# A change to a kernel

A Trainium2 kernel in raw Bass. Each change is traced through the code before it is run; then its result is given, and at the end why.

## The inputs

From the reference program:

~~~python
kernel_name = 'mk_seq_preln_d2_jaxref_r8_5db1d4'
~~~

The reference program's inputs, by name, type and shape:

~~~text
L0_attn_x: float32 [4, 512, 256]
L0_attn_Wq: float32 [256, 256]
L0_attn_bq: float32 [256]
L0_attn_Wkv: float32 [32, 256]
L0_attn_bkv: float32 [32]
L0_ffn_gate_w: float32 [2, 256]
L0_ffn_w_gate: float32 [2, 1024, 256]
L0_ffn_w_up: float32 [2, 1024, 256]
L0_ffn_w_down: float32 [2, 256, 1024]
L1_attn_W_xproj: float32 [48, 256]
L1_attn_W_dt: float32 [256, 32]
L1_attn_b_dt: float32 [256]
L1_attn_A_log: float32 [256, 8]
L1_attn_D_param: float32 [256]
L1_ffn_gate_w: float32 [64, 256]
L1_ffn_w_gate: float32 [64, 256, 176]
L1_ffn_w_up: float32 [64, 256, 176]
L1_ffn_w_down: float32 [64, 176, 256]
L1_ffn_sh_gate: float32 [352, 256]
L1_ffn_sh_up: float32 [352, 256]
L1_ffn_sh_down: float32 [256, 352]
~~~

## The kernel

This version passes the check below. Parts that the changes do not touch are left out, as marked.

~~~python
from contextlib import ExitStack
import concourse.bass as bass
from concourse import mybir
F32 = mybir.dt.float32
U32 = mybir.dt.uint32
I32 = mybir.dt.int32
ALU = mybir.AluOpType
ACT = mybir.ActivationFunctionType
AX = mybir.AxisListType.X
P = 128
B, L, D = 4, 512, 256
N = B * L
J = L // P
K = D // P
H, HD = 16, 16
QKV = D + 2 * HD
# ... lines 17 to 21 left out
NS = 8
R = D // 8
GROUP = 2
GROUPS = K * NS // GROUP
PER_CHUNK = GROUPS // K
HS_RING = 3
E, CAP, TOPK, F1 = 64, 64, 6, 176
# ... lines 29 to 33 left out
ROW_RING = 8
FSH = 2 * F1
SH_ROWS = [128, 128, FSH - 256]
XW = D + E
EMPTY = E * CAP
# ... lines 39 to 41 left out
YO_RING = 4
TILES = B * J
EPS = 1e-5
HALF_EXPONENT = 0x5F3759DF
# ... lines 46 to 52 stand in the diff
SOFT_ADD = (6.48052540348 ** 2 * SOFT_SCALE ** 2, 9.75099189671 ** 2 * SOFT_SCALE ** 2)
SF, ZS = 6, 5
GT = 4
TOP = 2 * J + 6
ROUNDS = CAP // 8
# ... lines 58 to 69 left out
def wait_from_one(eng, sem, count):
    if not isinstance(count, int) or count > 0:
        eng.wait_ge(sem, count)
def wait_apart(eng, passed, *waits):
    for sem, value in waits:
        wait_from_one(eng, sem, value)
    if any(not isinstance(v, int) for _, v in waits):
        eng.sem_inc(passed, 1)
def build(nc, x, wq_t, bq, wkv_t, bkv, gate0, wg0_t, wu0_t, wd0_t, wx_t, wdt_t, b_dt, a_log, d_par,
          gate1_t, wgu1, wd1, shg_t, shu_t, shd_t, out):
    with ExitStack() as ctx:
        def sb(name, shape, dt=F32):
            return ctx.enter_context(nc.sbuf_tensor(name, shape, dt))
        def ps(name):
            return ctx.enter_context(nc.psum_tensor(name, [P, 512], F32))
        def sem(name):
            return ctx.enter_context(nc.semaphore(name))
        x_res = sb("x_res", [P, B * J, D])
        ident = sb("ident", [P, P])
        before_me = sb("before_me", [P, P])
        ones = sb("ones", [P, P])
# ... lines 91 to 96 left out
        w_qkv = sb("w_qkv", [P, K, QKV])
# ... lines 98 to 103 left out
        in_front, start = {}, 0
# ... lines 105 to 130 left out
        w_g1 = sb("w_g1", [P, K, E])
        w_sh = sb("w_sh", [P, K, 2, FSH])
# ... lines 133 to 139 left out
        xn_attn_t = xn_t.rearrange("p (k j t) -> p k j t", k=K, j=J)
# ... lines 141 to 145 left out
        mix = in_front["mix"].rearrange("p (j d) -> p j d", j=J)
        rt = sb("rt", [P, 13, 2 * J])
        rt_ex = sb("rt_ex", [1, B, S0], I32)
        slot_idx = sb("slot_idx", [P, B, J], U32)
        slot_w = sb("slot_w", [P, B, J])
        xs_end = front_sizes["front_t"] + 2 * J * D
        xs = [mem.rearrange("p (s d) -> p s d", s=S0) for mem in (in_front["xs"], front_area[:, xs_end - S0 * D:xs_end])]
        sig = sb("sig", [P, 2, 512])
        xf = sb("xf", [P, J, XW])
# ... lines 155 to 165 stand in the diff
        delta = in_scan["delta"].rearrange("p (c l) -> p c l", c=K)
        d_a = in_scan["d_a"].rearrange("p (i n l) -> p i n l", i=2, n=GROUP)
        hs = in_scan["hs"].rearrange("p (i n l) -> p i n l", i=HS_RING, n=GROUP)
# ... lines 169 to 173 left out
        sc = sb("sc", [P, J, E])
# ... lines 175 to 205 left out
        gate_ps = [ps("gate_ps0"), ps("gate_ps1")]
        up_ps = [ps("up_ps0"), ps("up_ps1")]
        turn_ps = [ps("turn_ps0"), ps("turn_ps1")]
        ssm_ps = ps("ssm_ps")
        misc_ps = ps("misc_ps")
        y_ps = [ssm_ps, misc_ps]
        banks = (*gate_ps, *up_ps, *turn_ps, ssm_ps, misc_ps)
        sum_ps = {i: banks[i // 2][:, 0:D] for i in range(0, TILES, 2)}
        sorted_dram = [nc.dram_tensor(f"sorted_dram{b}", (SLOTS, D), F32).ap() for b in range(B)]
        ysorted_dram = nc.dram_tensor("ysorted_dram", (SLOTS, D), F32).ap()
        bc_dram = nc.dram_tensor("bc_dram", (2 * NS, L), F32).ap()
# ... lines 217 to 219 left out
        x_loaded = [sem(f"x_loaded{b}") for b in range(B)]
        w_attn_loaded = sem("w_attn_loaded")
# ... lines 222 to 228 left out
        sorted_clear = [sem(f"sorted_clear{b}") for b in range(B)]
        turn_filled = sem("turn_filled")
        turn_moved = sem("turn_moved")
        misc_filled = sem("misc_filled")
        misc_moved = sem("misc_moved")
# ... lines 234 to 236 left out
        gu_used = sem("gu_used")
        tanh_ready = sem("tanh_ready")
        silu_steps = sem("silu_steps")
        y_copied = sem("y_copied")
        ln_steps = [sem(f"ln_steps{i}") for i in range(4)]
        attn_steps = sem("attn_steps")
# ... lines 243 to 245 left out
        rows_sorted = sem("rows_sorted")
        sorted_loaded = sem("sorted_loaded")
        ys_stored = sem("ys_stored")
# ... lines 249 to 255 stand in the diff
        du_ready = sem("du_ready")
        diag_ready = sem("diag_ready")
        da_ready = sem("da_ready")
        dbu_ready = sem("dbu_ready")
        scanned = sem("scanned")
        hc_ready = sem("hc_ready")
        group_summed = sem("group_summed")
        y_moved = sem("y_moved")
# ... lines 264 to 269 stand in the diff
        table_stored = sem("table_stored")
        parts_clear = sem("parts_clear")
        out_stored = sem("out_stored")
# ... lines 273 to 276 left out
        xgt_ready = sem("xgt_ready")
# ... lines 278 to 290 left out
        passed = {e: sem(f"passed_{e}") for e in ("sp", "pool", "pe", "dve")}
# ... lines 292 to 310 left out
        streams = [("F", "ffn_in"), ("F", "ffn", 0), ("N", "ssm_norm"), ("F", "ffn", 1), ("G", "gates_in"), ("F", "ffn", 2),
                   ("B", "ssm_in"), ("B", "ssm_proj"), ("G", "gates"),
                   ("B", "ssm_exp"), ("F", "ffn", 3), ("B", "ssm_delta"), ("B", "ssm_a", 0), ("B", "ssm_a", 1), ("F", "ffn", 4),
                   ("G", "places"), ("B", "ssm", 0), ("B", "ssm_sum", 0), ("B", "ssm_a", 2), ("F", "ffn", 5), ("B", "ssm", 1),
                   ("G", "rounds", 0), ("B", "ssm_sum", 1), ("B", "ssm_a", 3), ("F", "ffn", 6), ("B", "ssm", 2),
                   ("B", "ssm_sum", 2), ("B", "ssm_a", 4), ("G", "rounds", 1), ("F", "ffn", 7), ("B", "ssm", 3), ("F", "ffn_load"),
                   ("B", "ssm_sum", 3), ("B", "move_sum", 0), ("B", "ssm_a", 5), ("F", "ffn", 8), ("B", "ssm", 4),
                   ("G", "rounds", 2), ("B", "ssm_a", 6), ("F", "ffn", 9), ("B", "ssm_sum", 4), ("B", "ssm", 5),
                   ("F", "ffn_end"), ("W", "weights_ahead"), ("B", "ssm_a", 7),
                   ("G", "shared_mm", 0), ("B", "ssm_sum", 5), ("G", "shared", 0), ("B", "ssm", 6), ("G", "shared_mm", 1),
                   ("B", "ssm_sum", 6), ("G", "shared", 1), ("G", "shared_mm", 2), ("B", "ssm", 7),
# ... lines 322 to 329 stand in the diff
            stages = []
            for side, name, *part in streams:
                at = batch[side]
                if not there[side]:
                    continue
                if name == "ffn":
                    stages += hidden(at, *part)
                elif name == "ffn_end":
                    stages += hidden_end(at)
                elif name != "ffn_load":
                    stages.append((name, at, *part))
                elif at + 1 < B:
                    stages.append((name, at + 1))
            return stages
        order = [*first, *(stage for b in range(B) for stage in turn_of(b)),
                 *((name, B - 1, *part) for name, *part in last)]
        order = [(*stage, 0)[0:3] for stage in order]
        TURNS = dict(attn_turn=2, attn_qkv=1, ffn_in=3, ffn_h=1, ssm_in=2, ssm_out=2, gates_in=2, places=1, tables=1)
# ... lines 348 to 353 stand in the diff
                    if name not in mine and name in uses:
                        ring.next(uses[name])
                if name in stages:
                    stages[name](batch, s)
        def run_pairs(part):
            for p in range(PAIRS):
                part(p)
        block = ctx.enter_context(nc.Block())
        @block.sync
        def _(sp):
            _, misc, _, _ = rings()
            def row(v, n):
                return v.rearrange("(o n) -> o n", o=1).broadcast_to([P, n])
            xv = x.rearrange("(t p) d -> p t d", p=P)
# ... lines 368 to 375 stand in the diff
                sp.dma_start(x_res[:, b * J:(b + 1) * J, :], xv[:, b * J:(b + 1) * J, :]).then_inc(x_loaded[b], 16)
            for e in range(2):
                for g, w in ((0, wg0_t), (1, wu0_t)):
# ... lines 379 to 386 left out
            sp.dma_start(w_g1[:], gate1_t.rearrange("(k p) n -> p k n", p=P)).then_inc(w_tail_loaded, 16)
            for g, w in ((0, shg_t), (1, shu_t)):
                sp.dma_start(w_sh[:, :, g, :], w.rearrange("(k p) f -> p k f", p=P)).then_inc(w_tail_loaded, 16)
            sp.dma_start(w_shd[:, 0:2, :], shd_t[0:256, :].rearrange("(c p) d -> p c d", p=P)).then_inc(w_tail_loaded, 16)
            sp.dma_start(w_shd[0:SH_ROWS[2], 2, :], shd_t[256:FSH, :]).then_inc(w_tail_loaded, 16)
            def ffn_load(b, _):
                wait_apart(sp, passed["sp"], (rows_sorted, (B if b % 2 else b + 1) * 16 * J))
                if b >= 2:
                    wait_apart(sp, passed["sp"], (x_after_ffn, (b - 1) * J))
                sp.dma_start(xs[b % 2], sorted_dram[b].rearrange("(s p) d -> p s d", p=P)).then_inc(sorted_loaded, 16)
            def ffn_out(b, _):
                wait_from_one(sp, yt_loaded, b * 16 * J)
                rows = ysorted_dram.rearrange("(s p) d -> p s d", p=P)
                for first, last in ((0, S0 - 1), (S0 - 1, S0)):
                    sp.wait_ge(y_copied, b * S0 + last)
                    sp.dma_start(rows[:, first:last, :], xs[b % 2][:, first:last, :]).then_inc(ys_stored, 16)
            def ssm_proj(b, _):
                _, use = misc.next(1 + K)
# ... lines 405 to 417 stand in the diff
                             xf[:]).then_inc(table_stored, 16)
            def ssm_exp(b, _):
                for j in range(J):
                    sp.dma_start(part_of[b * J + j].rearrange("p (r d) -> p r d", r=TOPK),
                                 zeros[:, 0:D].unsqueeze(1).broadcast_to([P, TOPK, D])).then_inc(parts_clear, 16)
            def weights(p):
                if p < AHEAD_IN_BIG:
# ... lines 425 to 430 stand in the diff
                    sp.wait_ge(hc_ready, B * GROUPS)
                else:
                    sp.wait_ge(down1_filled, p - RING + 1)
                sp.dma_start(gu1[p % RING], wgu1[p, :, :, :]).then_inc(pair_loaded[p % RING], 16)
                for c, rows in enumerate(F_ROWS):
                    sp.dma_start(dn1[p % RING][c], wd1[p, c * P:c * P + rows, :]).then_inc(pair_loaded[p % RING], 16)
# ... lines 437 to 454 left out
        def _(pool):
            nc.gpsimd.memset(zeros[:], 0.0).then_inc(pool_consts, 1)
            nc.gpsimd.memset(ones[:], 1.0).then_inc(pool_consts, 1)
# ... lines 458 to 495 left out
            def tables(b, _):
                pool.wait_ge(ids_steps, 6)
                pool.wait_ge(scratch_clear, 16)
                pool.wait_ge(table_stored, 16 * B)
# ... lines 500 to 510 left out
        def _(pe):
            turn, misc, gu, _ = rings()
            expert_of, gu_use, h_use = {}, {}, {}
            def transposes(blocks, *ready):
                slot, use = turn.next()
                wait_apart(pe, passed["pe"], (turn_moved, use - 1), *ready)
                for col, rows, width, src in blocks:
                    mm = pe.transpose(turn_ps[slot][0:width, col:col + rows], src, ident[0:rows, 0:rows])
                mm.then_inc(turn_filled, 1)
            def turn_tiles(src, tiles):
                for j0 in range(0, tiles, 2):
                    transposes([((jj * K + k) * P, P, P, src[:, j0 + jj, k * P:(k + 1) * P])
                                for jj in range(min(2, tiles - j0)) for k in range(K)])
                pe.wait_ge(turn_moved, turn.so_far())
            def attn_turn(b, _):
                if b == 0:
                    pe.wait_ge(pool_consts, 10)
                    pe.wait_ge(w_attn_loaded, 16 * 5)
                pe.wait_ge(ln_steps[0], (b + 1) * LN)
                turn_tiles(xn_a[b], J)
            def attn_qkv(b, j):
# ... lines 532 to 540 stand in the diff
                wait_from_one(pe, misc_moved, use)
                pe.matmul(misc_ps[:, 0:J], before_me[:], rt[:, 6, 0:J], start=True, stop=True)
                pe.matmul(misc_ps[:, J:2 * J], ones[:], rt[:, 6, 0:J], start=True, stop=True).then_inc(misc_filled, 1)
            def ffn_in(b, _):
                if b == 0:
                    pe.wait_ge(w_ffn_loaded, 16 * 6)
                wait_apart(pe, passed["pe"], (route_steps, (b + 1) * RT))
# ... lines 548 to 551 left out
            def ffn(b, s):
                j, half = s // HALF, s % HALF
                slot, use = gu.next()
                gu_use[b, s] = use
                wait_from_one(pe, gu_used, gu.free_at)
                for g, bank in ((0, gate_ps[slot]), (1, up_ps[slot])):
                    for k in range(K):
                        mm = pe.matmul(bank[:], xs_t[:, k, j, :],
                                       gu0[:, expert_of[b, j], k, g, half * 512:(half + 1) * 512],
                                       start=(k == 0), stop=(k == K - 1))
                mm.then_inc(gu_filled, 1)
            def ffn_h(b, s):
                pe.wait_ge(gu_used, gu_use[b, s] + 1)
                h_use[b, s] = turn.so_far()
                transposes([(c * P, P, P, h0[:, s % 2, c * P:(c + 1) * P]) for c in range(4)])
            def ffn_down(b, j):
                _, use = misc.next()
                pe.wait_ge(turn_moved, h_use[b, j * HALF + HALF - 1] + 1)
                wait_apart(pe, passed["pe"], (misc_moved, use))
                for half in range(HALF):
                    for c in range(4):
                        mm = pe.matmul(misc_ps[:, 0:D], h0_t[:, half, c * P:(c + 1) * P],
                                       dn0[:, expert_of[b, j], half * 4 + c, :],
                                       start=(half == 0 and c == 0), stop=(half == HALF - 1 and c == 3))
                mm.then_inc(misc_filled, 1)
# ... lines 577 to 580 left out
            def ssm_proj(b, _):
                _, use = misc.next()
                pe.wait_ge(misc_moved, use)
                for k in range(K):
                    mm = pe.matmul(misc_ps[0:R + 2 * NS, :], w_x[:, k, :], y_fm[:, k, :],
                                   start=(k == 0), stop=(k == K - 1))
                mm.then_inc(misc_filled, 1)
                for c in range(K):
                    _, use = misc.next()
                    pe.wait_ge(misc_moved, use)
                    pe.matmul(misc_ps[:], w_dt[:, c * P:(c + 1) * P], x_dbl[0:R, :], start=True, stop=True
                              ).then_inc(misc_filled, 1)
            def ssm_sum(b, g):
# ... lines 594 to 599 left out
                pe.wait_ge(hc_ready, b * GROUPS + g + 1)
                for n in range(GROUP):
                    mm = pe.matmul(ssm_ps[:], ident[:], hs[:, g % HS_RING, n, :], start=False,
                                   stop=(g % PER_CHUNK == PER_CHUNK - 1 and n == GROUP - 1))
                mm.then_inc(group_summed, 1)
            def ssm_out(b, _):
                pe.wait_ge(y_moved, (b + 1) * K)
                for j0 in range(0, J, 2):
                    transposes([((jj * K + c) * P, P, P, y_fm[:, c, (j0 + jj) * P:(j0 + jj + 1) * P])
                                for jj in range(2) for c in range(K)])
# ... lines 610 to 612 left out
                turn_tiles(xf, J)
            def gates(b, _):
                _, use = misc.next()
# ... lines 616 to 622 stand in the diff
                transposes([(q * P, P, P, placed[:, q * P:(q + 1) * P]) for q in range(2)], (top_steps, (b + 1) * TOP))
            def shared_mm(b, m):
                rows = SH_ROWS[m]
                slot, use = gu.next(2 if m == 2 else 1)
# ... lines 627 to 633 stand in the diff
                if m == 2:
                    shared_used[b] = gu.so_far()
            shared_used = {}
            def shared_out(b, h):
# ... lines 638 to 649 stand in the diff
                pe.wait_ge(turn_moved, turn.so_far())
            run(pe, dict(attn_turn=attn_turn, attn_qkv=attn_qkv, route_slots=route_slots, ffn_in=ffn_in, ffn=ffn, ffn_h=ffn_h,
                         ffn_down=ffn_down, ssm_in=ssm_in, ssm_proj=ssm_proj, ssm_sum=ssm_sum,
                         ssm_out=ssm_out, gates_in=gates_in, gates=gates, places=places, shared_mm=shared_mm, shared_out=shared_out, tables=tables))
            def turn_rows(p):
                slot = p % ROW_RING
                pe.wait_ge(xg_loaded[slot], 16 * (p // ROW_RING + 1))
                wait_from_one(pe, xgt_ready, p)
                for k in range(K):
                    mm = pe.transpose(turn_ps[0][:, k * P:(k + 1) * P], xg[slot][:, k * P:(k + 1) * P], ident[:])
                mm.then_inc(xg_turned, 1)
            def gate_up1(p):
# ... lines 662 to 664 left out
                for k in range(K):
                    for e in range(2):
                        mm = pe.matmul(gate_ps[p % 2][e * CAP:(e + 1) * CAP, 0:FSH],
                                       xg_t[:, p % 2, k, e * CAP:(e + 1) * CAP], gu1[p % RING][:, e * K + k, :],
                                       start=(k == 0), stop=(k == K - 1))
                mm.then_inc(gu1_filled, 1)
            def turn_h1(p):
                pe.wait_ge(h1_ready, p + 1)
                wait_from_one(pe, h1t_ready, p)
                for c, rows in enumerate(F_ROWS):
                    mm = pe.transpose(turn_ps[1][0:rows, c * P:(c + 1) * P], h1[:, p % 2, c * P:c * P + rows], ident[:])
                mm.then_inc(h1_turned, 1)
            def down1(p):
# ... lines 678 to 680 left out
                for c, rows in enumerate(F_ROWS):
                    for e in range(2):
                        mm = pe.matmul(y_ps[par][e * CAP:(e + 1) * CAP, 0:D],
                                       h1_t[0:rows, par, c, e * CAP:(e + 1) * CAP],
                                       dn1[p % RING][c][:, e * D:(e + 1) * D], start=(c == 0), stop=(c == 1))
                mm.then_inc(down1_filled, 1)
            def pair(p):
                gate_up1(p)
                if p + 1 < PAIRS:
                    turn_rows(p + 1)
                if p >= 1:
                    turn_h1(p - 1)
                if p >= 2:
                    down1(p - 2)
            turn_rows(0)
            run_pairs(pair)
# ... lines 697 to 704 stand in the diff
                mm.then_inc(parts_summed, 1)
        @block.scalar
        def _(act):
            act.preload_act_table_set("exp_and_others")
            turn, misc, gu, _ = rings()
            def move_turned(out_ap, of_bank):
                slot, use = turn.next()
                act.wait_ge(turn_filled, use + 1)
                nc.scalar.copy(out_ap, of_bank(turn_ps[slot])).then_inc(turn_moved, 1)
            def move_tiles(dst, tiles):
                for j0 in range(0, tiles, 2):
                    w = min(2, tiles - j0)
                    move_turned(dst[:, :, j0:j0 + w, :],
                                lambda bank: bank[:, 0:w * K * P].rearrange("p (j k t) -> p k j t", j=w, k=K))
            def attn_turn(b, _):
                move_tiles(xn_attn_t, J)
            def attn_qkv(b, j):
                slot, use = turn.next()
                act.wait_ge(turn_filled, use + 1)
                wait_from_one(act, attn_steps, b * AT)
                nc.scalar.copy(qkv[:, j, :], turn_ps[slot][:, 0:QKV]).then_inc(turn_moved, 1)
# ... lines 726 to 728 left out
            def attn_score(b, _):
                act.wait_ge(attn_steps, b * AT + AT_DIFF)
                nc.scalar.activation(att_s[:, 3, :], att_s[:, 2, :], ACT.Exp, scale=HD ** -0.5).then_inc(attn_exp, 1)
# ... lines 732 to 736 left out
            def half_tanh(rows, uses):
                slot, use = gu.next(uses)
                act.wait_ge(gu_filled, use + uses)
                wait_from_one(act, gu_used, gu.free_at)
# ... lines 741 to 744 left out
            def ffn_down(b, j):
                _, use = misc.next()
                act.wait_ge(misc_filled, use + 1)
                nc.scalar.copy(xs[b % 2][:, j, :], misc_ps[:, 0:D]).then_inc(misc_moved, 1)
                act.wait_ge(misc_moved, use + 1)
                act.sem_inc(y_copied, 1)
            def ffn(b, s):
                half_tanh(P, 1)
            def ssm_in(b, _):
                if b == 0:
                    act.wait_ge(w_ssm_loaded, 16 * 5)
                    nc.scalar.activation(a_col[:], a_col[:], ACT.Exp).then_inc(a_ready, 1)
                move_tiles(back_t, J)
            def ssm_proj(b, _):
# ... lines 759 to 765 stand in the diff
                    act.wait_ge(misc_filled, use + 1)
                    nc.scalar.activation(sp_z[:, c, :], misc_ps[:], ACT.Identity, bias=bdt_col[:, c:c + 1]
                                         ).then_inc(misc_moved, 1)
                act.wait_ge(misc_moved, use + 1)
                act.sem_inc(z_copied, 1)
            def ssm_exp(b, _):
                done = b * SF
                act.wait_ge(z_copied, b + 1)
                nc.scalar.activation(sp_e, sp_z, ACT.Abs).then_inc(sp_funcs, 1)
                act.wait_ge(sp_funcs, done + 1)
                nc.scalar.activation(soft_t, sp_e, ACT.Tanh, scale=0.5).then_inc(sp_funcs, 1)
                nc.scalar.activation(delta, sp_e, ACT.Exp, scale=-2.0).then_inc(sp_funcs, 1)
                act.wait_ge(sp_funcs, done + 3)
# ... lines 779 to 785 left out
            def ssm_a(b, g):
# ... lines 787 to 791 left out
                wait_from_one(act, scanned, b * GROUPS + max(g - 1, 0))
                for n in range(GROUP):
                    nc.scalar.activation(d_a[:, g % 2, n, 1:L], delta[:, c, 1:L], ACT.Exp,
                                         scale=a_col[:, c, n0 + n:n0 + n + 1]).then_inc(da_ready, 1)
            def move_sum(b, c):
# ... lines 797 to 803 stand in the diff
                nc.scalar.activation(sc[:], sc[:], ACT.Exp).then_inc(gate_exp, 1)
            def places(b, _):
                wait_from_one(act, round_steps, b * RD)
                act.wait_ge(dve_consts, 4)
                move_turned(work[:, CAP:CAP + 2 * P], lambda bank: bank[:, 0:2 * P])
            def shared_mm(b, m):
                half_tanh(SH_ROWS[m], 2 if m == 2 else 1)
            def tables(b, _):
                move_turned(ids_t, lambda bank: bank[:, 0:E])
            run(act, dict(attn_turn=attn_turn, attn_qkv=attn_qkv, attn_score=attn_score, route_gate=route_gate, ffn_in=ffn_in, ffn=ffn,
                          ffn_h=ffn_h, ffn_down=ffn_down, ssm_in=ssm_in, ssm_proj=ssm_proj, ssm_exp=ssm_exp,
                          ssm_delta=ssm_delta, ssm_a=ssm_a, move_sum=move_sum, gates_in=gates_in, gates=gates, places=places, shared_mm=shared_mm,
                          tables=tables),
# ... lines 817 to 837 left out
            for n, i in enumerate(i0 + half for i0 in range(0, TILES, 2) for half in (1, 0)):
                act.wait_ge(out_ready, n + 1)
                act.dma_start(out[i * P:(i + 1) * P, :], x_res[:, i, :]).then_inc(out_stored, 16)
        @block.vector
        def _(dve):
            turn, misc, gu, silu_ring = rings()
            tt, ts, stt = nc.vector.tensor_tensor, nc.vector.tensor_scalar, nc.vector.scalar_tensor_tensor
# ... lines 845 to 847 left out
            def norm(n, b, dst):
                s, w, mv = ln_steps[n], ln_w[n], ln_mv[n]
                for j in range(J):
                    nc.vector.bn_stats(ln_st[n][:, j, :], x_res[:, b * J + j, :]).then_inc(s, 1)
                wait_apart(dve, passed["dve"], (s, b * LN + J))
# ... lines 853 to 855 left out
                ts(w[:, 0, :], mv[:, :, 1], EPS, None, ALU.add).then_inc(s, 1)
# ... lines 857 to 859 left out
                ts(r.bitcast(I32), v.bitcast(I32), -0.5, float(HALF_EXPONENT), ALU.mult, ALU.add).then_inc(s, 1)
                dve.wait_ge(s, root + 2)
                tt(t, r, r, ALU.mult).then_inc(s, 1)
                dve.wait_ge(s, root + 3)
                tt(t, t, v, ALU.mult).then_inc(s, 1)
                dve.wait_ge(s, root + 4)
                stt(out=t, in0=t, scalar=-10.0 / 3.0, in1=t, op0=ALU.add, op1=ALU.mult).then_inc(s, 1)
                dve.wait_ge(s, root + 5)
                stt(out=r, in0=t, scalar=5.0, in1=r, op0=ALU.add, op1=ALU.mult).then_inc(s, 1)
                dve.wait_ge(s, root + 6)
                tt(t, r, r, ALU.mult).then_inc(s, 1)
# ... lines 871 to 873 left out
                stt(out=r, in0=t, scalar=1.5 / CUBE, in1=r, op0=ALU.add, op1=ALU.mult).then_inc(s, 1)
# ... lines 875 to 883 left out
            w4 = mix.rearrange("p j (h d) -> p j h d", h=H)
            score, best, diff, ex, den, rec, prob = (att_s[:, r, :] for r in range(7))
            def attn_score(b, _):
# ... lines 887 to 911 stand in the diff
            def route_gate(b, _):
                wait_from_one(dve, rows_sorted, b * 16 * J)
                norm(1, b, xn_f)
                dve.wait_ge(ln_steps[1], (b + 1) * LN)
                s = route_steps
                if b == 0:
                    dve.wait_ge(w_attn_loaded, 16 * 5)
                    tt(g0_row[:, 1, :], g0_row[:, 1, :], g0_row[:, 0, :], ALU.subtract).then_inc(gap_ready, 1)
# ... lines 920 to 928 left out
            def route_slots(b, _):
                s = route_steps
                dve.wait_ge(route_exp, b + 1)
                ts(rt[:, 4, 0:J], rt[:, 3, 0:J], 1.0, None, ALU.add).then_inc(s, 1)
# ... lines 933 to 935 left out
                dve.wait_ge(misc_filled, use + 1)
                nc.vector.tensor_copy(rt[:, 7, :], misc_ps[:, 0:2 * J]).then_inc(misc_moved, 1)
                dve.wait_ge(misc_moved, use + 1)
                nc.vector.tensor_tensor_scan(rt[:, 8, 0:J], ones[:, 0:J], rt[:, 7, J:2 * J], 0.0,
                                             ALU.mult, ALU.add).then_inc(s, 1)
                tt(rt[:, 9, 0:J], rt[:, 7, 0:J], rt[:, 7, J:2 * J], ALU.subtract).then_inc(s, 1)
                tt(rt[:, 10, 0:J], rt[:, 6, 0:J], last_slot[:], ALU.mult).then_inc(s, 1)
                dve.wait_ge(s, b * RT + J + 7)
                tt(rt[:, 11, 0:J], rt[:, 9, 0:J], rt[:, 8, 0:J], ALU.add).then_inc(s, 1)
                dve.wait_ge(s, b * RT + J + 8)
                tt(rt[:, 12, 0:J], tok_local[:], rt[:, 11, 0:J], ALU.subtract).then_inc(s, 1)
                dve.wait_ge(s, b * RT + J + 9)
                tt(slot_idx[:, b, :], rt[:, 12, 0:J], rt[:, 10, 0:J], ALU.add).then_inc(s, 1)
                ts(rt_ex[:, b, :], tile_thr[:], rt[0:1, 8, J - 1:J], None, ALU.is_le).then_inc(s, 1)
            def silu(rows, dst, uses):
                slot, use = gu.next(uses)
# ... lines 952 to 958 left out
                for u in range(0, 512, w):
                    stt(out=dst[:, u:u + w], in0=s[:, u:u + w], scalar=0.5, in1=up_ps[slot][0:rows, u:u + w],
                        op0=ALU.mult, op1=ALU.mult).then_inc(gu_used, 1)
            def ffn(b, s):
                silu(P, h0[:, s % 2, :], 1)
            def ffn_out(b, _):
                dve.wait_ge(yt_loaded, (b + 1) * 16 * J)
                for j in range(J):
                    xt = x_res[:, b * J + j, :]
                    stt(out=xt, in0=xs[b % 2][:, j, :], scalar=slot_w[:, b, j:j + 1], in1=xt,
                        op0=ALU.mult, op1=ALU.add).then_inc(x_after_ffn, 1)
                wait_apart(dve, passed["dve"], (x_after_ffn, (b + 1) * J))
            def ssm_norm(b, _):
                wait_from_one(dve, group_summed, b * GROUPS)
# ... lines 973 to 979 left out
            def ssm_delta(b, _):
                s, done = z_steps, b * ZS
                dve.wait_ge(sp_funcs, b * SF + 3)
                stt(out=delta, in0=soft_t, scalar=1.0, in1=delta, op0=ALU.add, op1=ALU.mult).then_inc(s, 1)
                dve.wait_ge(sp_funcs, b * SF + 4)
                stt(out=soft_t, in0=soft_t, scalar=3.0, in1=sp_e, op0=ALU.add, op1=ALU.mult).then_inc(s, 1)
                for i, square in enumerate((soft_s0, soft_s1)):
                    dve.wait_ge(sp_funcs, b * SF + 5 + i)
                    dve.wait_ge(s, done + 2 + i)
                    stt(out=soft_t, in0=square, scalar=SOFT_ADD[i], in1=soft_t, op0=ALU.add, op1=ALU.mult
                        ).then_inc(s, 1)
                dve.wait_ge(s, done + 4)
                stt(out=delta, in0=sp_z, scalar=0.0, in1=soft_t, op0=ALU.max, op1=ALU.add).then_inc(s, 1)
            def ssm(b, g):
# ... lines 994 to 1001 stand in the diff
                    dve.wait_ge(du_ready, b * K + c + 1)
                wait_from_one(dve, group_summed, at - HS_RING + 1)
                tt(buf, sp_z[:, c, :].unsqueeze(1).broadcast_to([P, GROUP, L]), bc[:, n0:n0 + GROUP, :], ALU.mult
                   ).then_inc(dbu_ready, 1)
                dve.wait_ge(da_ready, at * GROUP + GROUP)
                dve.wait_ge(dbu_ready, at + 1)
                nc.vector.tensor_tensor_scan(buf.rearrange(flat), d_a[:, g % 2, :, :].rearrange(flat),
                                             buf.rearrange(flat), 0.0, ALU.mult, ALU.add).then_inc(scanned, 1)
                dve.wait_ge(scanned, at + 1)
                tt(buf, buf, bc[:, NS + n0:NS + n0 + GROUP, :], ALU.mult).then_inc(hc_ready, 1)
            def ssm_out(b, _):
                for j0 in range(0, J, 2):
                    slot, use = turn.next()
                    dve.wait_ge(turn_filled, use + 1)
                    xb = x_res[:, bass.ds(b * J + j0, 2), :]
                    tt(xb, xb, turn_ps[slot][:].rearrange("p (j d) -> p j d", j=2), ALU.add).then_inc(x_after_ssm, 1)
                wait_apart(dve, passed["dve"], (x_after_ssm, (b + 1) * (J // 2)))
                dve.sem_inc(turn_moved, J // 2)
            def gates_in(b, _):
                wait_apart(dve, passed["dve"], (table_stored, b * 16))
                norm(3, b, xf)
            def gates(b, _):
                _, use = misc.next()
                s = gate_steps
                dve.wait_ge(misc_filled, use + 1)
# ... lines 1027 to 1029 left out
                tt(sc[:], lg, wide(sc_s[:, 0, :], E), ALU.subtract).then_inc(misc_moved, 1)
                dve.wait_ge(gate_exp, b + 1)
                reduce(sc_s[:, 1, :], sc[:], AX, ALU.add).then_inc(s, 1)
# ... lines 1033 to 1036 left out
                tt(sc66[:, :, 0:E], sc[:], wide(sc_s[:, 2, :], E), ALU.mult).then_inc(s, 1)
# ... lines 1038 to 1065 left out
            def rounds(b, m):
# ... lines 1067 to 1069 left out
                first, last = m * ROUNDS // 3, (m + 1) * ROUNDS // 3
# ... lines 1071 to 1081 left out
            def shared(b, m):
                silu(SH_ROWS[m], hsh_t[0:SH_ROWS[m], m, :], 2 if m == 2 else 1)
            def shared_out(b, h):
                _, use = misc.next()
                dve.wait_ge(misc_filled, use + 1)
                xb = x_res[:, bass.ds(b * J + 2 * h, 2), :]
# ... lines 1088 to 1094 left out
            def tables(b, _):
# ... lines 1096 to 1104 left out
                for e in range(2):
                    rows = slice(e * CAP, (e + 1) * CAP)
                    nc.vector.tensor_copy(idx_put[rows, :], by_pair[rows, :, e]).then_inc(ids_steps, 1)
                dve.wait_ge(ids_steps, 5)
                ts(idx_get, idx_put, 3, None, ALU.logical_shift_right).then_inc(ids_steps, 1)
            run(dve, dict(attn_in=attn_in, attn_score=attn_score, attn_add=attn_add,
# ... lines 1111 to 1113 left out
                          shared_out=shared_out, rounds=rounds, tables=tables),
                [(turn, TURNS, ("ssm_out", "tables")),
                 (misc, MISCS, ("route_slots", "gates", "shared_out"))])
            def weigh(p):
                par, slot, at_yo = p % 2, p % ROW_RING, p % YO_RING
                dve.wait_ge(down1_filled, p + 1)
                wait_from_one(dve, rows_put[at_yo], 16 * (p // YO_RING))
                for e in range(2):
                    rows = slice(e * CAP, (e + 1) * CAP)
# ... lines 1123 to 1125 left out
            def pair(p):
# ... lines 1127 to 1129 left out
                stt(out=s, in0=s, scalar=1.0, in1=gate_ps[par][:, 0:F1], op0=ALU.add, op1=ALU.mult
# ... lines 1131 to 1133 left out
                    ).then_inc(h1_ready, 1)
                if p >= 2:
                    weigh(p - 2)
# ... lines 1137 to 1142 stand in the diff
                dve.wait_ge(part_loaded[i + 1], 16)
                tt(part[:, 0:half], part[:, 0:half], part[:, half:2 * half], ALU.add).then_inc(part_steps, 1)
                dve.wait_ge(part_steps, 3 * (i // 2) + 1)
                tt(part[:, 0:D], part[:, 0:D], part[:, D:2 * D], ALU.add).then_inc(part_steps, 1)
                tt(xt, xt, part[:, 2 * D:3 * D], ALU.add).then_inc(part_steps, 1)
                dve.wait_ge(part_steps, 3 * (i // 2) + 3)
                tt(xt, xt, part[:, 0:D], ALU.add).then_inc(out_ready, 1)
                dve.wait_ge(parts_summed, i // 2 + 1)
                tt(x_res[:, i, :], x_res[:, i, :], sum_ps[i], ALU.add).then_inc(out_ready, 1)
# ... lines 1152 to 1182 left out
~~~

## The check

Each version is built for the chip and then run in the instruction-level simulator with its race detector on. The run must end, and the outputs must be finite and agree with the reference within bounds. A version can fail by a data race, a semaphore race, a deadlock, NaN or inf, wrong values, a read of memory that it has not written, or a refusal by the build. The simulator fills memory that was never written with NaN and refuses most reads of bytes that still belong to an earlier tile.

## Change 1, to the kernel above

~~~diff
--- before.py
+++ after.py
@@ -46,7 +46,7 @@
 CUBE = 8.0 / 3.0
 ROOT = 9
 LN = 3 * J + ROOT
-AT_DIFF, AT = 4, 9
+AT_DIFF, AT = 5, 10
 RT_SEL, RT_DIFF, RT = J + 1, J + 2, J + 11
 SOFT_SCALE = 1.89029794104e-5 ** 0.25
 SOFT_SHIFT = (-9.09250326656 * SOFT_SCALE, 3.31676656464 * SOFT_SCALE)
@@ -155,11 +155,11 @@
         qkv = xf[:, :, 0:QKV]
         back_t = sb("back_t", [P, K, J, P])
         y_fm = back_t[:].rearrange("p k j t -> p k (j t)")
-        gate_t = sb("gate_t", [P, K, J, P])
-        gate_fm = gate_t[:].rearrange("p k j t -> p k (j t)")
-        x_dbl_area = sb("x_dbl", [P, L])
-        x_dbl = x_dbl_area[0:R + 2 * NS, :]
-        b_qkv = x_dbl_area[64:65, 0:QKV]
+        gate_mem = [sb("gate_t", [P, K * J * P])[:], in_front["mix"]]
+        gate_t = [gate_mem[b == 1].rearrange("p (k j t) -> p k j t", k=K, j=J) for b in range(B)]
+        gate_fm = [gate_mem[b == 1].rearrange("p (k t) -> p k t", k=K) for b in range(B)]
+        x_dbl = sb("x_dbl", [R + 2 * NS, L])
+        b_qkv = sb("b_qkv", [P, QKV])
         bc = sb("bc", [P, 2 * NS, L])
         sp_z = in_scan["sp_z"].rearrange("p (c l) -> p c l", c=K)
         hsh_t = sb("hsh_t", [P, 3, L])
@@ -249,7 +249,7 @@
         yt_loaded = sem("yt_loaded")
         x_after_ffn = sem("x_after_ffn")
         bc_stored = sem("bc_stored")
-        bc_loaded = [sem(f"bc_loaded{i}") for i in range(PER_CHUNK)]
+        bc_loaded = sem("bc_loaded")
         z_copied = sem("z_copied")
         z_steps = sem("z_steps")
         sp_funcs = sem("sp_funcs")
@@ -264,6 +264,8 @@
         x_after_ssm = sem("x_after_ssm")
         gate_steps = sem("gate_steps")
         gate_exp = sem("gate_exp")
+        last_filled = sem("last_filled")
+        last_added = sem("last_added")
         scores_copied = sem("scores_copied")
         top_steps = sem("top_steps")
         round_steps = sem("round_steps")
@@ -322,8 +324,7 @@
                    ("G", "shared", 2), ("B", "ssm_sum", 7), ("W", "weights_more"), ("B", "move_sum", 1), ("B", "ssm_out"),
                    ("G", "shared_out", 0), ("G", "shared_out", 1)]
         last = [("gates_in",), ("gates",), ("places",), ("rounds", 0), ("rounds", 1), ("rounds", 2), ("shared_mm", 0),
-                ("shared_mm", 1), ("tables",), ("shared", 0), ("shared", 1), ("shared_mm", 2), ("shared", 2),
-                ("shared_out", 0), ("shared_out", 1)]
+                ("shared_mm", 1), ("tables",), ("shared", 0), ("shared", 1), ("shared_mm", 2), ("shared", 2)]
         def turn_of(b):
             batch = {"F": b + 1, "B": b, "N": b, "G": b - 1, "W": b}
             there = {"F": b + 1 < B, "B": True, "N": True, "G": b > 0, "W": b == B - 1}
@@ -348,6 +349,9 @@
         MISCS = dict(route_slots=1, ssm_proj=1 + K, gates=1, shared_out=1, ffn_down=1)
         def rings():
             return Ring(2), Ring(1), Ring(2), Ring(1)
+        def gu_uses_to(*last):
+            done = order[0:order.index(last) + 1]
+            return sum(2 if name == "shared_mm" and s == 2 else 1 for name, _, s in done if name in ("ffn", "shared_mm"))
         def run(eng, stages, skips=()):
             for name, batch, s in order:
                 for ring, uses, mine in skips:
@@ -368,8 +372,8 @@
             sp.dma_start(x_res[:, 0:J, :], xv[:, 0:J, :]).then_inc(x_loaded[0], 16)
             sp.dma_start(w_qkv[:, :, 0:D], wq_t.rearrange("(k p) n -> p k n", p=P)).then_inc(w_attn_loaded, 16)
             sp.dma_start(w_qkv[:, :, D:QKV], wkv_t.rearrange("(k p) n -> p k n", p=P)).then_inc(w_attn_loaded, 16)
-            sp.dma_start(b_qkv[:, 0:D], bq.rearrange("(o n) -> o n", o=1)).then_inc(w_attn_loaded, 16)
-            sp.dma_start(b_qkv[:, D:QKV], bkv.rearrange("(o n) -> o n", o=1)).then_inc(w_attn_loaded, 16)
+            sp.dma_start(b_qkv[:, 0:D], row(bq, D)).then_inc(w_attn_loaded, 16)
+            sp.dma_start(b_qkv[:, D:QKV], row(bkv, 2 * HD)).then_inc(w_attn_loaded, 16)
             sp.dma_start(g0_row[:].rearrange("p e d -> p (e d)"),
                          row(gate0.rearrange("e d -> (e d)"), 2 * D)).then_inc(w_attn_loaded, 16)
             for b in range(1, B):
@@ -405,13 +409,10 @@
                 wait_apart(sp, passed["sp"], (misc_moved, use + 1))
                 sp.dma_start(bc_dram, x_dbl[R:R + 2 * NS, :]).then_inc(bc_stored, 16)
                 wait_apart(sp, passed["sp"], (bc_stored, (b + 1) * 16))
-                part = GROUP * L
-                to, of = bc[:].rearrange("p (h n) l -> p h (n l)", h=2), bc_dram.rearrange("(h n) l -> h (n l)", h=2)
-                for i in range(PER_CHUNK):
-                    wait_from_one(sp, hc_ready, b * GROUPS - PER_CHUNK + i + 1)
-                    sp.dma_start(to[:, :, i * part:(i + 1) * part],
-                                 of[:, i * part:(i + 1) * part].unsqueeze(0).broadcast_to([P, 2, part])
-                                 ).then_inc(bc_loaded[i], 16)
+                wait_apart(sp, passed["sp"], (hc_ready, b * GROUPS))
+                sp.dma_start(bc[:].rearrange("p n l -> p (n l)"),
+                             bc_dram.rearrange("(o n) l -> o (n l)", o=1).broadcast_to([P, 2 * NS * L])
+                             ).then_inc(bc_loaded, 16)
             def places(b, _):
                 wait_apart(sp, passed["sp"], (scores_copied, b + 1))
                 sp.dma_start(table[0:N, :].rearrange("(b j p) d -> p b j d", b=B, p=P)[:, b, :, :],
@@ -425,6 +426,7 @@
                     sp.wait_ge(y_copied, B * S0)
                 elif p < AHEAD_EARLY:
                     sp.wait_ge(x_after_ffn, B * J)
+                    sp.wait_ge(gu_used, gu_uses_to("shared_mm", 1, 2))
                 elif p < RING - 1:
                     sp.wait_ge(group_summed, B * GROUPS)
                 elif p < RING:
@@ -532,9 +534,9 @@
                 slot, use = turn.next()
                 pe.wait_ge(turn_moved, use - 1)
                 for k in range(K):
-                    pe.matmul(turn_ps[slot][:, 0:QKV], xn_attn_t[:, k, j, :], w_qkv[:, k, :], start=(k == 0), stop=False)
-                pe.matmul(turn_ps[slot][:, 0:QKV], ones[64:65, :], b_qkv, start=False, stop=True
-                          ).then_inc(turn_filled, 1)
+                    mm = pe.matmul(turn_ps[slot][:, 0:QKV], xn_attn_t[:, k, j, :], w_qkv[:, k, :],
+                                   start=(k == 0), stop=(k == K - 1))
+                mm.then_inc(turn_filled, 1)
             def route_slots(b, _):
                 pe.wait_ge(route_steps, b * RT + RT_SEL)
                 _, use = misc.next()
@@ -616,7 +618,7 @@
                 pe.wait_ge(misc_moved, use)
                 for j in range(J):
                     for k in range(K):
-                        mm = pe.matmul(misc_ps[:, j * E:(j + 1) * E], gate_t[:, k, j, :], w_g1[:, k, :],
+                        mm = pe.matmul(misc_ps[:, j * E:(j + 1) * E], gate_t[b][:, k, j, :], w_g1[:, k, :],
                                        start=(k == 0), stop=(k == K - 1))
                 mm.then_inc(misc_filled, 1)
             def places(b, _):
@@ -627,7 +629,7 @@
                 pe.wait_ge(gu_used, gu.free_at)
                 for g, bank in ((0, gate_ps[slot]), (1, up_ps[slot])):
                     for k in range(K):
-                        mm = pe.matmul(bank[0:rows, :], w_sh[:, k, g, m * P:m * P + rows], gate_fm[:, k, :],
+                        mm = pe.matmul(bank[0:rows, :], w_sh[:, k, g, m * P:m * P + rows], gate_fm[b][:, k, :],
                                        start=(k == 0), stop=(k == K - 1))
                     if g == 1 or m == 2:
                         mm.then_inc(gu_filled, 1)
@@ -638,12 +640,14 @@
                 pe.wait_ge(gu_used, shared_used[b])
                 _, use = misc.next()
                 pe.wait_ge(misc_moved, use)
+                shared_down(misc_ps, h).then_inc(misc_filled, 1)
+            def shared_down(bank, h):
                 for jj in range(2):
                     for m, rows in enumerate(SH_ROWS):
-                        mm = pe.matmul(misc_ps[:, jj * D:(jj + 1) * D],
+                        mm = pe.matmul(bank[:, jj * D:(jj + 1) * D],
                                        hsh_t[0:rows, m, (2 * h + jj) * P:(2 * h + jj + 1) * P],
                                        w_shd[0:rows, m, :], start=(m == 0), stop=(m == 2))
-                mm.then_inc(misc_filled, 1)
+                return mm
             def tables(b, _):
                 pe.wait_ge(ids_steps, 3)
                 transposes([(0, CAP, P, ids.rearrange("e a s -> e (a s)"))])
@@ -697,8 +701,13 @@
             turn_h1(PAIRS - 1)
             down1(PAIRS - 2)
             down1(PAIRS - 1)
+            pe.wait_ge(gu_used, shared_used[B - 1])
+            for h in range(2):
+                shared_down(up_ps[h], h).then_inc(last_filled, 1)
             for i in range(0, TILES, 2):
                 pe.wait_ge(part_loaded[i], 16)
+                if banks[i // 2] in up_ps:
+                    pe.wait_ge(last_added, 2)
                 for k in range(TOPK):
                     mm = pe.matmul(sum_ps[i], ident[:], parts[i][:, k * D:(k + 1) * D],
                                    start=(k == 0), stop=(k == TOPK - 1))
@@ -759,7 +768,7 @@
                 _, use = misc.next()
                 act.wait_ge(misc_filled, use + 1)
                 wait_from_one(act, bc_stored, b * 16)
-                nc.scalar.copy(x_dbl, misc_ps[0:R + 2 * NS, :]).then_inc(misc_moved, 1)
+                nc.scalar.copy(x_dbl[:], misc_ps[0:R + 2 * NS, :]).then_inc(misc_moved, 1)
                 wait_from_one(act, dbu_ready, b * GROUPS)
                 for c in range(K):
                     _, use = misc.next()
@@ -797,7 +806,7 @@
                 act.wait_ge(group_summed, b * GROUPS + (c + 1) * PER_CHUNK)
                 nc.scalar.copy(y_fm[:, c, :], ssm_ps[:]).then_inc(y_moved, 1)
             def gates_in(b, _):
-                move_tiles(gate_t, J)
+                move_tiles(gate_t[b], J)
             def gates(b, _):
                 _, use = misc.next()
                 act.wait_ge(misc_moved, use + 1)
@@ -887,25 +896,29 @@
                 dve.wait_ge(qkv_copied, b + 1)
                 q4 = qkv[:, :, 0:D].rearrange("p j (h d) -> p j h d", h=H)
                 k4 = qkv[:, :, D:D + HD].unsqueeze(2).broadcast_to([P, J, H, HD])
+                if b == 0:
+                    dve.wait_ge(w_attn_loaded, 16 * 5)
+                tt(qkv, qkv, b_qkv[:].unsqueeze(1).broadcast_to([P, J, QKV]), ALU.add).then_inc(attn_steps, 1)
+                dve.wait_ge(attn_steps, b * AT + 1)
                 tt(w4, q4, k4, ALU.mult).then_inc(attn_steps, 1)
-                dve.wait_ge(attn_steps, b * AT + 1)
+                dve.wait_ge(attn_steps, b * AT + 2)
                 reduce(score, mix.rearrange("p j (h d) -> p (j h) d", h=H), AX, ALU.add).then_inc(attn_steps, 1)
-                dve.wait_ge(attn_steps, b * AT + 2)
+                dve.wait_ge(attn_steps, b * AT + 3)
                 reduce(best, score.unsqueeze(2), AX, ALU.max).then_inc(attn_steps, 1)
-                dve.wait_ge(attn_steps, b * AT + 3)
+                dve.wait_ge(attn_steps, b * AT + 4)
                 tt(diff, score, best, ALU.subtract).then_inc(attn_steps, 1)
             def attn_add(b, _):
                 v4 = qkv[:, :, D + HD:QKV].unsqueeze(2).broadcast_to([P, J, H, HD])
                 dve.wait_ge(attn_exp, b + 1)
                 reduce(den, ex.unsqueeze(2), AX, ALU.add).then_inc(attn_steps, 1)
-                dve.wait_ge(attn_steps, b * AT + 5)
+                dve.wait_ge(attn_steps, b * AT + 6)
                 recip(rec, den).then_inc(attn_steps, 1)
-                dve.wait_ge(attn_steps, b * AT + 6)
+                dve.wait_ge(attn_steps, b * AT + 7)
                 tt(prob, ex, rec, ALU.mult).then_inc(attn_steps, 1)
-                dve.wait_ge(attn_steps, b * AT + 7)
+                dve.wait_ge(attn_steps, b * AT + 8)
                 tt(w4, v4, prob.rearrange("p (j h) -> p j h", j=J).unsqueeze(3).broadcast_to([P, J, H, HD]),
                    ALU.mult).then_inc(attn_steps, 1)
-                dve.wait_ge(attn_steps, b * AT + 8)
+                dve.wait_ge(attn_steps, b * AT + 9)
                 xb = x_res[:, bass.ds(b * J, J), :]
                 tt(xb, xb, mix, ALU.add).then_inc(attn_steps, 1)
                 wait_apart(dve, passed["dve"], (attn_steps, (b + 1) * AT))
@@ -994,8 +1007,8 @@
                 c, n0 = g // PER_CHUNK, g % PER_CHUNK * GROUP
                 flat = "p n l -> p (n l)"
                 buf, at = hs[:, g % HS_RING, :, :], b * GROUPS + g
-                if c == 0:
-                    dve.wait_ge(bc_loaded[g], (b + 1) * 16)
+                if g == 0:
+                    dve.wait_ge(bc_loaded, (b + 1) * 16)
                 if n0 == 0:
                     dve.wait_ge(z_steps, (b + 1) * ZS)
                     tt(sp_z[:, c, :], delta[:, c, :], y_fm[:, c, :], ALU.mult).then_inc(du_ready, 1)
@@ -1137,6 +1150,11 @@
             run_pairs(pair)
             for p in (PAIRS - 2, PAIRS - 1):
                 weigh(p)
+            for h in range(2):
+                dve.wait_ge(last_filled, h + 1)
+                xb = x_res[:, bass.ds((B - 1) * J + 2 * h, 2), :]
+                tt(xb, xb, up_ps[h][:].rearrange("p (j d) -> p j d", j=2), ALU.add).then_inc(last_added, 1)
+            dve.wait_ge(last_added, 2)
             half = part_size // 2
             for i in range(0, TILES, 2):
                 part, xt = parts[i + 1], x_res[:, i + 1, :]
~~~

### Trace

1. Hunks, in order.
- Constants: AT_DIFF 4→5, AT 9→10.
- Buffers: `gate_mem` puts batch 1's gate tile in `in_front["mix"]`; `x_dbl` becomes [48, 512]; `b_qkv` becomes its own [P, 288].
- Semaphores: `bc_loaded` becomes one; `last_filled` and `last_added` are new.
- `last` drops `shared_out` 0 and 1. `gu_uses_to` is new.
- SP: broadcast bias loads, a single `bc` load, an extra `gu_used` wait in `weights`.
- PE: no bias matmul; `gate_t[b]` and `gate_fm[b]`; `shared_down`; a tail into `up_ps`.
- ACT: `x_dbl[:]` and `gate_t[b]`.
- DVE: bias add, renumbered waits, one `bc_loaded` wait, tail adds.

2. Do the `attn_steps` numbers agree? For b=0 `attn_score` increments at bias add (1), `w4` (2), `score` (3), `best` (4), `diff` (5). Its waits are 1, 2, 3, 4, each naming the instruction just before. ACT waits `b * AT + AT_DIFF` = 5, which is `diff`. `attn_add`: `den` 6, wait 6; `rec` 7, wait 7; `prob` 8, wait 8; `w4` 9, wait 9; residual 10. For b=3 the base is 30 and the end 40. ACT's next copy into `qkv` waits `b * AT`, so the in-place add and the `v4` read are over. The counts agree.

3. Who writes `b_qkv` before its first read? Two DMAs with `row(bq, D)` and `row(bkv, 2 * HD)` fill columns 0:256 and 256:288 on 128 partitions. Five DMAs increment `w_attn_loaded`, and DVE waits `16 * 5` at b=0 before the add. The add has two SBUF inputs, both from partition 0, so the quadrant warning on the Trainium skill's VectorE page does not apply. The PE group now has stop at k=1 and start at k=0, a complete group. The bias is added to q, k and v before any use, so the arithmetic is unchanged apart from rounding.

4. Does removing the x_dbl overlay break anything? ACT writes all 48 rows from `misc_ps[0:48]`; PE reads 0:32 and SP stores 32:48. The write still waits `bc_stored, b * 16`. Dedicated `b_qkv` adds 1152 bytes per partition, while `x_dbl` keeps its 2048. Most allocations are left out, so no total can be formed; the old row-64 overlay hints at little spare space, and that stays a risk.

5. Is one `bc` load ordered on both sides? GROUPS is 8 and PER_CHUNK is 4. For b=1 SP waits `hc_ready` 8, so all eight `buf * bc` multiplies of batch 0 have completed, and each followed its `dbu` multiply through `scanned`. The old fourth part waited the same 8, so the SP queue stalls no longer than it did. The destination is 16*512 = 8192 floats, a 32 KiB run per partition, and the source has the same count. DVE waits `(b + 1) * 16` at g=0; later groups follow on the same queue. Batch b+1's increments cannot start before batch b's wait passed, because `hc_ready` lies after it, so the full 16 counts one DMA. Closed by `wait_apart(sp, passed["sp"], (hc_ready, b * GROUPS))`.

6. Batch 1's gate tile in `mix`: what else touches those bytes? The size fits: K*J*P = 1024 = J*D. The turn streams carry no attention stage, so attention sits in `first`, and its last read of `mix` ends with `wait_apart(... (attn_steps, (b + 1) * AT))`. ACT's write in turn 2 waits `turn_filled`, whose transposes read `xf` after DVE's `norm(3, ...)`, later on DVE than that wait. The PE reads follow `pe.wait_ge(turn_moved, turn.so_far())` in `turn_tiles`. Both neighbours are ordered.

7. Can the expert weights overwrite `mix` too soon? `weights` for p from AHEAD_IN_BIG to below AHEAD_EARLY now waits `gu_used` for everything up to ("shared_mm", 1, 2). Order entries are cut to three fields, so `index` finds that tuple. The sum counts 1 per ffn, 1 for m=0 and m=1, and 2 for m=2; `silu` with two uses loops over halves and increments twice. DVE's silu order matches: shared 0, 1, 2 follow their `shared_mm` with no ffn between. The wait is met in turn 2 or soon after, before turn 3's loads, so there is no cycle. Loads of later p follow on the same SP queue.

8. Does `xs[1]` share bytes with `mix`? `xs[1]` ends at `front_sizes["front_t"] + 2 * J * D` and is live for batch 3 in turn 2, beside gates for batch 1. The order of pieces in `in_front` is left out, so this cannot be settled. No printed line shows an overlap.

9. Batches 0, 2 and 3 share the old tile. Batch 2's `gates_in` copies wait PE transposes issued after batch 0's and 1's `shared_mm`, and the Trainium skill's TensorE page says matmuls complete in program order. Batch 3 after batch 2 is alike.

10. Tail on PE. `shared_down(up_ps[h], h)` needs three things: `hsh_t` written, `up_ps` no longer read, and banks free. `pe.wait_ge(gu_used, shared_used[B - 1])` covers the last silu, which writes `hsh_t` and reads `up_ps`. During the pairs PE uses `gate_ps`, `turn_ps` and `y_ps` (`ssm_ps`, `misc_ps`), none of them `up_ps`. In each bank jj=0 finishes m=0..2 before jj=1 starts; the second start clears bits, not data (the Trainium skill's PSUM page), so the first half survives. Whether late buffers such as `parts` overlay `hsh_t` or `w_shd` is in omitted lines.

11. Tail on DVE. It waits `last_filled` 1, adds `up_ps[0]` into tiles 12 and 13; waits 2, adds `up_ps[1]` into tiles 14 and 15; then waits `last_added` 2 before any later `x_res` add. PE's `sum_ps` banks for i=4 and 6 are `banks[2]` and `banks[3]`, the two `up_ps`, and PE waits `last_added` 2 there. i=0 and 2 write `gate_ps`. PE gives both `last_filled` increments before waiting, so no cycle. Output stores wait `out_ready`, later still.

12. Does dropping two `shared_out` stages leave a stale count? Each engine walks the same `order`, so the misc ring shrinks alike. Batch 3's `gates` read of `misc_ps` is waited for by ACT through `misc_moved`, and then by DVE through `gate_exp`, ahead of the pairs. Semaphore total falls by three and rises by two.

13. Weighing: no printed line shows a fault. The riskiest new access is batch 1's gate tile in `mix`, closed against the weight loads by `sp.wait_ge(gu_used, gu_uses_to("shared_mm", 1, 2))`. An overlay in omitted allocations (a race) ranks first among the remaining doubts, then a lack of space for `b_qkv`. The forecast is a pass.

Verdict before the run: it passes the check (chance of passing: 66 in 100).

### Result

The version failed with a data race.

~~~text
PsumBankConflict: PSUM bank conflict (core 0): PE WRITE(gate_ps0) and the earlier DVE READ(gate_ps0) both use PSUM bank 0, partitions 0-31, and nothing orders them: the earlier instruction is DVE instruction #880 and engine PE is only synchronized with DVE instructions through #877.
Prior Instruction I-7340 : DVE TensorScalarPtr wait:S[tanh_ready]>=52 out=[dt.float32@sig_set:[[1024, 96], [1, 512]]] in=[dt.float32@sig_set:[[1024, 96], [1, 512]], 1, dt.float32@gate_ps0_set:[[512, 96], [1, 512]]] op0=AluOpType.add reverse0=False op1=AluOpType.mult reverse1=False apply_transpose=False is_tensor_scalar_addr=False is_scalar_tensor_tensor=True is_tensor_tensor_scan=False negate_second_output=False  update:S[silu_steps]++1
Current Instruction I-4083 :  PE Matmult wait:S[xgt_ready]>=1 out=[dt.float32@gate_ps0_set:[[512, 64], [1, 352]]] in=[dt.float32@big_set:[[12288, 128], [1, 352]], dt.float32@bc_set+2624:[[8192, 128], [1, 64]]] start_tensor_calc=True stop_tensor_calc=False tile_size=(128, 64) tile_position=(0, 0) 
~~~

## Trying a fix

The PE Matmult, I-4083, is `gate_up1(0)`: 64 partitions, 352 columns, first write to `gate_ps0`. The earlier DVE instruction #880, I-7340, covers 96 rows, which is `SH_ROWS[2]` = 352 - 256: the gate product of `silu` for the last `shared` 2. PE is synchronized only through #877. Previously `shared_out` in `last` made PE wait `gu_used` for `shared_used[B - 1]` before the pairs. The change drops those stages and places that wait after `down1(PAIRS - 1)`, so it guards `up_ps` but not `gate_ps`. The repair must order all pair writes after the last silu. Moving the wait before `turn_rows(0)` covers both slots, ACT's tanh reads through DVE's `tanh_ready` wait, and the later `shared_down`, which follows in PE order.

~~~diff
--- before.py
+++ after.py
@@ -697,4 +697,5 @@
                 if p >= 2:
                     down1(p - 2)
+            pe.wait_ge(gu_used, shared_used[B - 1])
             turn_rows(0)
             run_pairs(pair)
@@ -702,5 +703,4 @@
             down1(PAIRS - 2)
             down1(PAIRS - 1)
-            pe.wait_ge(gu_used, shared_used[B - 1])
             for h in range(2):
                 shared_down(up_ps[h], h).then_inc(last_filled, 1)
~~~

The final `gu_used` increments follow DVE's read of `gate_ps0`, so PE can no longer write it early. No count or space changes. The wait needs only PE matmuls already issued, ACT's tanh and DVE's silu, none of which depends on the pairs, so no cycle arises. The remaining risk is a late buffer in omitted allocations that overlays `hsh_t` or `w_shd`, now read after the pairs; a pass is likely. Chance of passing: 86 in 100.

The patched version passed the check.

The run confirms that moving the wait clears the reported conflict and that no second fault shows in the simulator; the patched version was not run on a chip. It cures the fault and keeps the tail into `up_ps`. "The repair must order all pair writes after the last silu" is too wide: only the `gate_ps` writes need it. `turn_rows(0)` writes `turn_ps[0]`, which that silu does not read, so by the printed lines the wait could also stand just after it.

## Why change 1 failed

The Trainium skill's PSUM page gives the rule: engines that share a bank and quadrant must be ordered by semaphore. Before the change, PE's `gu_used` wait in `shared_out` for batch 3 protected these lines. That count rises only at silu's final `stt`, after the gate read. A chip would be harmed if the accesses meet, with `PSUM_COLLISION` and wrong reads, or if PE overwrites unread gate values.

The trace in hindsight. Step 12 asked only whether dropping two `shared_out` stages left a stale count, and checked ring and semaphore totals. It never listed the wait leaving with them, `pe.wait_ge(gu_used, shared_used[b])`. Step 10 had already met that wait in its new place and tested it for `up_ps` and `hsh_t` alone. It listed `gate_ps` among the pair loop's banks and concluded "none of them `up_ps`", without asking who still read `gate_ps`.

The printed PE code shows what to ask: `ffn` waits `gu_used` before writing either `gate_ps` or `up_ps`, so that count guards both. `gate_up1` writes `gate_ps[p % 2]`, and the first printed PE wait on `h1_ready` comes in `turn_h1(0)`, after `gate_up1(0)` and `gate_up1(1)`.

Step 13's "no printed line shows a fault" is false, since these lines show it, and its forecast of a pass was wrong. Its choice of batch 1's gate tile as the riskiest access looked away from the pair loop. The doubts in step 13 about overlays and space did not appear in the run, and the patched version passed.

To carry over. When a stage is dropped or its work moved later, list every wait it held and check each access that the wait ordered, in PSUM or SBUF, on the same engine or on another that is ordered through it, between the wait's old and new place. An access that another wait still orders is safe. Checking only the banks of the moved work is not enough.
